# A change to a kernel

A Trainium2 kernel in raw Bass. Each change is traced through the code before it is run; then its result is given, and at the end why.

## The inputs

The reference program's inputs, by name, type and shape:

~~~text
r_x_num: float32 [1024, 13]
r_x_cat: int32 [1024, 26]
L0_rec_bias: float32 [1]
L0_rec_w_num: float32 [13, 1]
L0_rec_lin_cat: float32 [26, 12500, 1]
L0_rec_v_num: float32 [13, 64]
L0_rec_v_cat: float32 [26, 12500, 64]
L0_rec_W1: float32 [1677, 1024]
L0_rec_b1: float32 [1024]
L0_rec_W2: float32 [1024, 512]
L0_rec_b2: float32 [512]
L0_rec_W3: float32 [512, 256]
L0_rec_b3: float32 [256]
L0_rec_Wo: float32 [256, 1]
L0_rec_bo: float32 [1]
~~~

## The kernel

This version passes the check below.

~~~python
from contextlib import ExitStack
import concourse.bass as bass
from concourse import mybir
F32 = mybir.dt.float32
F32R = mybir.dt.float32r
I32 = mybir.dt.int32
ALU = mybir.AluOpType
ACT = mybir.ActivationFunctionType
AX_X = mybir.AxisListType.X
P = 128
BATCH = 1024
TILES = BATCH // P
FIELDS = 26
VOCAB = 12500
K = 64
ROW = K + 1
PAIR = 2 * ROW
N_NUM = 13
H1, H2, H3 = 1024, 512, 256
BANK = 512
HALVES = H1 // BANK
KB = FIELDS // 2
GROUPS = (KB + 1) // 2
BLOCKS = [list(range(2 * g, min(2 * g + 2, KB))) for g in range(GROUPS)]
EARLY = KB - len(BLOCKS[-1])
PART = 32
NUM_K = 3 * PART
C_FM = H1
FM_COLS = ROW + 1
NUM_COLS = C_FM + FM_COLS
Z_FM = H3
Z_SQ = Z_FM + FM_COLS
RAW_SLOTS = 4
W2_CHUNK = H1 // H2
W2_CHUNKS = (H1 // P) // W2_CHUNK
CHUNKS = KB + W2_CHUNKS + 1
IN_FLIGHT = 2
SPLIT_BEFORE = [3, 5, 8, 10, 12, 14, 15, 15, 16, 17, 18]
GATHERED = 16
def deepfm(nc, table, x_cat, x_num, w_num, W1, W2, W3, vectors, out):
    with ExitStack() as ctx:
        def sb(name, shape, dt=F32):
            return ctx.enter_context(nc.sbuf_tensor(name, shape, dt))
        def sem(name):
            return ctx.enter_context(nc.semaphore(name))
        raw = sb("raw", [P, RAW_SLOTS * H1])
        w1_hi = sb("w1_hi", [P, KB, H1], F32R)
        w1_lo = sb("w1_lo", [P, KB, H1], F32R)
        w2_hi = sb("w2_hi", [P, H1 // P, H2], F32R)
        w2_lo = sb("w2_lo", [P, H1 // P, H2], F32R)
        w3_hi = sb("w3_hi", [P, H2 // P, H3], F32R)
        w3_lo = sb("w3_lo", [P, H2 // P, H3], F32R)
        wnum = sb("wnum", [NUM_K, NUM_COLS], F32R)
        vectors_all = sb("vectors_all", [P, H2 + 2 * H3])
        b2, b3, wo = (vectors_all[:, a:b] for a, b in ((0, H2), (H2, H2 + H3), (H2 + H3, H2 + 2 * H3)))
        vnum_sq = sb("vnum_sq", [PART, 1])
        ident = sb("ident", [P, P])
        cat = sb("cat", [P, TILES * FIELDS], I32)
        wrap = sb("wrap", [P, TILES * FIELDS], I32)
        first_row = sb("first_row", [P, TILES * FIELDS], I32)
        rows = [sb(f"rows{p}", [P, FIELDS], I32) for p in range(2)]
        emb = [sb(f"emb{p}", [P, FIELDS * ROW]) for p in range(2)]
        xnum = [sb(f"xnum{p}", [NUM_K, P]) for p in range(2)]
        xnum_r = [sb(f"xnum_r{p}", [NUM_K, P], F32R) for p in range(2)]
        xnum_sq = [sb(f"xnum_sq{p}", [PART, P]) for p in range(2)]
        x_hi = [sb(f"x_hi{s}", [P, 2 * P], F32R) for s in range(2)]
        x_lo = [sb(f"x_lo{s}", [P, 2 * P], F32R) for s in range(2)]
        h = sb("h", [P, H1 + H2])
        h1, h2 = h[:, 0:H1], h[:, H1:]
        hT_hi = [sb(f"hT_hi{s}", [P, BANK], F32R) for s in range(2)]
        hT_lo = [sb(f"hT_lo{s}", [P, BANK], F32R) for s in range(2)]
        pair_sum = sb("pair_sum", [P, PAIR])
        emb_sum = [sb(f"emb_sum{p}", [P, ROW]) for p in range(2)]
        emb_sq = [sb(f"emb_sq{p}", [P, 2]) for p in range(2)]
        total = sb("total", [P, ROW])
        score = sb("score", [P, 4])
        y = sb("y", [P, TILES])
        wnum_raw = emb[1][0:NUM_K, 0:NUM_COLS]
        sq_out_0 = [h[:, :], hT_hi[0][:, 0:P]]
        sq_out = [raw[:, 0:EARLY * P], raw[:, EARLY * P:KB * P]]
        deep_in = raw[:, 2 * H1:2 * H1 + H3]
        deep_out = raw[:, 2 * H1 + H3:2 * H1 + 2 * H3]
        ssq_out = raw[:, 3 * H1:3 * H1 + K]
        acc = [[ctx.enter_context(nc.psum_tensor(f"acc{p}{h}", [P, BANK], F32)) for h in range(HALVES)]
               for p in range(2)]
        xT = [ctx.enter_context(nc.psum_tensor(f"xT{s}", [P, BANK], F32)) for s in range(2)]
        hT = ctx.enter_context(nc.psum_tensor("hT", [P, BANK], F32))
        Z = ctx.enter_context(nc.psum_tensor("Z", [P, BANK], F32))
        cat_loaded = sem("cat_loaded")
        wnum_loaded = sem("wnum_loaded")
        vectors_loaded = sem("vectors_loaded")
        chunk_loaded = [sem(f"chunk_loaded{s}") for s in range(RAW_SLOTS)]
        xnum_loaded = [sem(f"xnum_loaded{p}") for p in range(2)]
        gathered = [[sem(f"gathered{p}{g}") for g in range(GROUPS)] for p in range(2)]
        gather_open = sem("gather_open")
        stored = sem("stored")
        first_row_ready = sem("first_row_ready")
        ident_zero = sem("ident_zero")
        ident_ready = sem("ident_ready")
        rows_step = sem("rows_step")
        rows_ready = sem("rows_ready")
        wnum_round = sem("wnum_round")
        wnum_ready = sem("wnum_ready")
        vnum_sq_ready = sem("vnum_sq_ready")
        w_hi_ready = sem("w_hi_ready")
        w_lo_ready = sem("w_lo_ready")
        xnum_round = sem("xnum_round")
        xnum_ready = sem("xnum_ready")
        x_turned = sem("x_turned")
        x_hi_ready = sem("x_hi_ready")
        x_lo_ready = sem("x_lo_ready")
        x_used = sem("x_used")
        acc_done = [sem(f"acc_done{h}") for h in range(HALVES)]
        h1_taken = [sem(f"h1_taken{h}") for h in range(HALVES)]
        h_turned = sem("h_turned")
        h_hi_ready = sem("h_hi_ready")
        h_lo_ready = sem("h_lo_ready")
        l2_done = sem("l2_done")
        h2_taken = sem("h2_taken")
        l3_done = sem("l3_done")
        fm_done = sem("fm_done")
        z_free = sem("z_free")
        sum_early = sem("sum_early")
        sum_pairs = sem("sum_pairs")
        sum_done = sem("sum_done")
        sq_done = sem("sq_done")
        squares_ready = sem("squares_ready")
        deep_done = sem("deep_done")
        total_ready = sem("total_ready")
        ssq_ready = sem("ssq_ready")
        inter_ready = sem("inter_ready")
        y_ready = sem("y_ready")
        def slot(p, g):
            return (p * GROUPS + g) % 2
        def group_no(t, g):
            return t * GROUPS + g
        def pairs(p, k0, k1):
            return emb[p][:, :].rearrange("b (k e) -> b k e", e=PAIR)[:, k0:k1, :]
        def chunk_slot(j):
            return j % RAW_SLOTS
        def chunk_raw(j):
            return raw[:, chunk_slot(j) * H1:(chunk_slot(j) + 1) * H1]
        def chunk_split(j):
            if j < KB:
                return w1_hi[:, j, :], w1_lo[:, j, :]
            if j < KB + W2_CHUNKS:
                b = (j - KB) * W2_CHUNK
                return [w[:, b:b + W2_CHUNK, :].rearrange("p b n -> p (b n)") for w in (w2_hi, w2_lo)]
            return [w[:, :, :].rearrange("p b n -> p (b n)") for w in (w3_hi, w3_lo)]
        def chunks_before(n):
            return range(SPLIT_BEFORE[n - 1] if n else 0, SPLIT_BEFORE[n]) if n < len(SPLIT_BEFORE) else []
        block = ctx.enter_context(nc.Block())
        @block.sync
        def _(sp):
            sp.dma_start(cat[:, :], x_cat).then_inc(cat_loaded, 16)
            def load_xnum(t, p):
                sp.dma_start(xnum[p][:, :], x_num[:, bass.ds(t * P, P)]).then_inc(xnum_loaded[p], 16)
            def load_chunk(j):
                if j >= IN_FLIGHT:
                    sp.wait_ge(chunk_loaded[chunk_slot(j - IN_FLIGHT)], 16 * ((j - IN_FLIGHT) // RAW_SLOTS + 1))
                if j >= RAW_SLOTS:
                    sp.wait_ge(w_lo_ready, j - RAW_SLOTS + 1)
                if j < KB:
                    src = W1[j * P:(j + 1) * P, :]
                    dst = chunk_raw(j)
                elif j < KB + W2_CHUNKS:
                    b = (j - KB) * W2_CHUNK
                    src = W2.rearrange("(b p) n -> p b n", p=P)[:, b:b + W2_CHUNK, :]
                    dst = chunk_raw(j).rearrange("p (b n) -> p b n", n=H2)
                else:
                    src = W3.rearrange("(b p) n -> p b n", p=P)
                    dst = chunk_raw(j).rearrange("p (b n) -> p b n", n=H3)
                sp.dma_start(dst, src).then_inc(chunk_loaded[chunk_slot(j)], 16)
            sp.dma_start(wnum_raw, w_num).then_inc(wnum_loaded, 16)
            load_xnum(0, 0)
            for j in range(RAW_SLOTS):
                load_chunk(j)
            load_xnum(1, 1)
            for j in range(RAW_SLOTS, CHUNKS):
                load_chunk(j)
            sp.dma_start(vectors_all[:, :], vectors.to_broadcast((P, H2 + 2 * H3))).then_inc(vectors_loaded, 16)
            with sp.Fori(0, (TILES - 2) // 2) as i:
                for p in range(2):
                    sp.wait_ge(xnum_ready, 2 * i + p + 1)
                    load_xnum(2 * i + p + 2, p)
            sp.wait_ge(y_ready, TILES)
            sp.dma_start(out, y[:, :]).then_inc(stored, 16)
            sp.wait_ge(stored, 16)
        @block.gpsimd
        def _(pool):
            pool.iota(first_row[:, :].rearrange("p (t f) -> p t f", f=FIELDS),
                      pattern=[[0, TILES], [VOCAB, FIELDS]], base=0, channel_multiplier=0).then_inc(first_row_ready, 1)
            pool.memset(ident[:, :], 0.0).then_inc(ident_zero, 1)
            pool.wait_ge(ident_zero, 1)
            pool.affine_select(out=ident[:, :], in_=ident[:, :], compare_op=ALU.not_equal, fill=1.0, base=0,
                               pattern=[[-1, P]], channel_multiplier=1).then_inc(ident_ready, 1)
            def gather(t, p):
                pool.wait_ge(rows_ready, t + 1)
                pool.sem_inc(gather_open, 1)
                for f in range(FIELDS):
                    pool.indirect_dma_start(
                        emb[p][:, f * ROW:(f + 1) * ROW], None, table,
                        bass.IndirectOffsetOnAxis(ap=rows[p][:, f:f + 1], axis=0),
                    ).then_inc(gathered[p][f // 4], GATHERED)
            gather(0, 0)
            pool.wait_ge(wnum_ready, 1)
            pool.wait_ge(vnum_sq_ready, 1)
            gather(1, 1)
            with pool.Fori(0, (TILES - 2) // 2) as i:
                for p in range(2):
                    pool.wait_ge(x_turned, group_no(2 * i + p + 1, 0))
                    pool.wait_ge(sum_done, 2 * i + p + 1)
                    pool.wait_ge(sq_done, 2 * i + p + 1)
                    gather(2 * i + p + 2, p)
        @block.tensor
        def _(pe):
            def turn_x(t, p, g, use):
                pe.wait_ge(gathered[p][g], 2 * len(BLOCKS[g]) * GATHERED * use)
                for n, k in enumerate(BLOCKS[g]):
                    mm = pe.transpose(xT[slot(p, g)][:, n * P:(n + 1) * P], pairs(p, k, k + 1)[:, 0, 1:1 + P],
                                      ident[:, :])
                mm.then_inc(x_turned, 1)
            def layer1_num(t, p):
                pe.wait_ge(xnum_ready, t + 1)
                for h in range(HALVES):
                    pe.matmul(acc[p][h][:, :], xnum_r[p][:, :], wnum[:, h * BANK:(h + 1) * BANK],
                              start=True, stop=False)
            def layer1(t, p, g, split_waits=False, between=None):
                s, last = slot(p, g), g == GROUPS - 1
                pe.wait_ge(x_hi_ready, group_no(t, g) + 1)
                for h in range(HALVES):
                    cols = slice(h * BANK, (h + 1) * BANK)
                    for n, k in enumerate(BLOCKS[g]):
                        if split_waits and h == 0:
                            pe.wait_ge(w_lo_ready, k + 1)
                        xh = x_hi[s][:, n * P:(n + 1) * P]
                        pe.matmul(acc[p][h][:, :], xh, w1_hi[:, k, cols], start=False, stop=False)
                        pe.matmul(acc[p][h][:, :], xh, w1_lo[:, k, cols], start=False, stop=False)
                    if h == 0:
                        pe.wait_ge(x_lo_ready, group_no(t, g) + 1)
                    for n, k in enumerate(BLOCKS[g]):
                        mm = pe.matmul(acc[p][h][:, :], x_lo[s][:, n * P:(n + 1) * P], w1_hi[:, k, cols],
                                       start=False, stop=last and k == BLOCKS[g][-1])
                    if last:
                        mm.then_inc(acc_done[h], 1)
                    if h == 0 and between:
                        between()
                if not last:
                    mm.then_inc(x_used, 1)
            def turn_h1(t, half, bank):
                pe.wait_ge(h1_taken[half], t + 1)
                for n in range(BANK // P):
                    mm = pe.transpose(bank[:, n * P:(n + 1) * P], h1[:, half * BANK + n * P:half * BANK + (n + 1) * P],
                                      ident[:, :])
                mm.then_inc(h_turned, 1)
            def layer2(t, ks, bank, c0=0, c1=H2):
                for k in ks:
                    half, n = divmod(k, BANK // P)
                    if k % W2_CHUNK == 0 or k == ks[0]:
                        pe.wait_ge(w_lo_ready, KB + k // W2_CHUNK + 1)
                    if n == 0 or k == ks[0]:
                        pe.wait_ge(h_hi_ready, 3 * t + half + 1)
                    hh = hT_hi[half][:, n * P:(n + 1) * P]
                    pe.matmul(bank[:, 0:c1 - c0], hh, w2_hi[:, k, c0:c1], start=(k == 0), stop=False)
                    pe.matmul(bank[:, 0:c1 - c0], hh, w2_lo[:, k, c0:c1], start=False, stop=False)
                for k in ks:
                    half, n = divmod(k, BANK // P)
                    if n == 0 or k == ks[0]:
                        pe.wait_ge(h_lo_ready, 3 * t + half + 1)
                    mm = pe.matmul(bank[:, 0:c1 - c0], hT_lo[half][:, n * P:(n + 1) * P], w2_hi[:, k, c0:c1],
                                   start=False, stop=(k == H1 // P - 1))
                if ks[-1] == H1 // P - 1:
                    mm.then_inc(l2_done, 1)
            def turn_h2(taken, bank, c0=0, c1=H2):
                pe.wait_ge(h2_taken, taken)
                for n in range((c1 - c0) // P):
                    mm = pe.transpose(bank[:, n * P:(n + 1) * P], h2[:, c0 + n * P:c0 + (n + 1) * P], ident[:, :])
                mm.then_inc(h_turned, 1)
            def fm_numeric(t, p, bank):
                pe.matmul(bank[:, Z_FM:Z_FM + FM_COLS], xnum_r[p][:, :], wnum[:, C_FM:C_FM + FM_COLS],
                          start=True, stop=True)
                pe.matmul(bank[:, Z_SQ:Z_SQ + 1], xnum_sq[p][:, :], vnum_sq[:, :], start=True,
                          stop=True).then_inc(fm_done, 1)
            def layer3(split, ks, hi, lo, bank):
                pe.wait_ge(h_hi_ready, split)
                for n, k in enumerate(ks):
                    pe.matmul(bank[:, 0:H3], hi[:, n * P:(n + 1) * P], w3_hi[:, k, :], start=(k == 0), stop=False)
                    pe.matmul(bank[:, 0:H3], hi[:, n * P:(n + 1) * P], w3_lo[:, k, :], start=False, stop=False)
                pe.wait_ge(h_lo_ready, split)
                for n, k in enumerate(ks):
                    mm = pe.matmul(bank[:, 0:H3], lo[:, n * P:(n + 1) * P], w3_hi[:, k, :], start=False,
                                   stop=(k == H2 // P - 1))
                if ks[-1] == H2 // P - 1:
                    mm.then_inc(l3_done, 1)
            def tile(t, p, use, first=False):
                turn_x(t, p, 0, use)
                if first:
                    pe.wait_ge(wnum_ready, 1)
                    pe.wait_ge(vnum_sq_ready, 1)
                layer1_num(t, p)
                if not first:
                    turn_h1(t - 1, 0, hT)
                for g in range(GROUPS):
                    if not first:
                        if g == 1:
                            pe.wait_ge(h_lo_ready, 3 * (t - 1) + 1)
                            turn_h1(t - 1, 1, hT)
                            pe.wait_ge(z_free, t)
                            layer2(t - 1, [0, 1, 2], Z)
                        if g == 2:
                            layer2(t - 1, [3, 4, 5], Z)
                        if g == 3:
                            layer2(t - 1, [6, 7], Z)
                        if g == 4:
                            turn_h2(t, hT)
                        if g == 5:
                            fm_numeric(t - 1, 1 - p, Z)
                            pe.wait_ge(w_lo_ready, CHUNKS)
                            layer3(3 * t, range(H2 // P), hT_hi[0], hT_lo[0], Z)
                    if g < GROUPS - 1:
                        layer1(t, p, g, first, lambda: turn_x(t, p, g + 1, use))
                    else:
                        layer1(t, p, g, first)
            pe.wait_ge(ident_ready, 1)
            tile(0, 0, 1, first=True)
            with pe.Fori(0, (TILES - 2) // 2) as i:
                tile(2 * i + 1, 1, i + 1)
                tile(2 * i + 2, 0, i + 2)
            t, p = TILES - 1, (TILES - 1) % 2
            tile(t, p, TILES // 2)
            fm_numeric(t, p, acc[1 - p][1])
            turn_h1(t, 0, hT)
            turn_h1(t, 1, xT[0])
            layer2(t, range(H1 // P), acc[1 - p][0], 0, H2 // 2)
            layer2(t, range(H1 // P // 2), acc[p][0], H2 // 2, H2)
            turn_h2(t + 1, xT[1], 0, H2 // 2)
            layer2(t, range(H1 // P // 2, H1 // P), acc[p][0], H2 // 2, H2)
            pe.wait_ge(z_free, t + 1)
            layer3(3 * (t + 1), [0, 1], x_hi[0], x_lo[0], Z)
            turn_h2(t + 2, hT, H2 // 2, H2)
            layer3(3 * (t + 1) + 1, [2, 3], x_hi[1], x_lo[1], Z)
        @block.scalar
        def _(act):
            def split_hi(j):
                act.wait_ge(chunk_loaded[chunk_slot(j)], 16 * (j // RAW_SLOTS + 1))
                act.activation(chunk_split(j)[0], chunk_raw(j), ACT.Copy).then_inc(w_hi_ready, 1)
            def x_part(t, p, g, first=False):
                s, n = slot(p, g), len(BLOCKS[g]) * P
                act.wait_ge(x_turned, group_no(t, g) + 1)
                if g >= 2:
                    act.wait_ge(x_used, x_uses(t, g - 2))
                elif not first:
                    if g == 0:
                        act.wait_ge(x_used, x_uses(t - 1, GROUPS - 2))
                    else:
                        act.wait_ge(acc_done[1], t)
                act.activation(x_hi[s][:, 0:n], xT[s][:, 0:n], ACT.Copy).then_inc(x_hi_ready, 1)
            def x_uses(t, g):
                return t * (GROUPS - 1) + g + 1
            def take_h1(t, p):
                act.wait_ge(acc_done[0], t + 1)
                act.activation(h1[:, 0:BANK], acc[p][0][:, :], ACT.Copy).then_inc(h1_taken[0], 1)
            def h_part(turned, bank, hi):
                act.wait_ge(h_turned, turned)
                act.activation(hi, bank, ACT.Relu).then_inc(h_hi_ready, 1)
            def squares(p, n, out=sq_out):
                k0, k1 = [(0, EARLY), (EARLY, KB)][n]
                op = act.activation(out[n].rearrange("b (k e) -> b k e", e=P),
                                    pairs(p, k0, k1)[:, :, 1:1 + P], ACT.Square, accum_out=emb_sq[p][:, n:n + 1])
                if n == 1:
                    op.then_inc(sq_done, 1)
            def tile(t, p, first=False):
                def split_chunks(n):
                    if first:
                        for j in chunks_before(GROUPS + n):
                            split_hi(j)
                take_h1(t - 1, 1 - p)
                split_chunks(0)
                x_part(t, p, 0)
                h_part(3 * t - 2, hT[:, :], hT_hi[0][:, :])
                split_chunks(1)
                x_part(t, p, 1)
                h_part(3 * t - 1, hT[:, :], hT_hi[1][:, :])
                split_chunks(2)
                x_part(t, p, 2)
                split_chunks(3)
                x_part(t, p, 3)
                x_part(t, p, 4)
                h_part(3 * t, hT[:, :], hT_hi[0][:, :])
                x_part(t, p, 5)
                if first:
                    act.wait_ge(w_lo_ready, CHUNKS)
                else:
                    act.wait_ge(squares_ready, t - 1)
                squares(p, 0)
                x_part(t, p, 6)
                squares(p, 1)
            act.wait_ge(wnum_loaded, 16)
            act.activation(wnum[:, :], wnum_raw, ACT.Copy).then_inc(wnum_round, 1)
            for g in range(GROUPS):
                for j in chunks_before(g):
                    split_hi(j)
                if g == GROUPS - 1:
                    squares(0, 0, sq_out_0)
                x_part(0, 0, g, first=True)
            squares(0, 1, sq_out_0)
            tile(1, 1, first=True)
            with act.Fori(0, (TILES - 2) // 2) as i:
                for p in range(2):
                    tile(2 * i + 2 + p, p)
            t, p = TILES - 1, (TILES - 1) % 2
            take_h1(t, p)
            h_part(3 * t + 1, hT[:, :], hT_hi[0][:, :])
            h_part(3 * t + 2, xT[0][:, :], hT_hi[1][:, :])
            for half in range(2):
                h_part(3 * t + 3 + half, [xT[1], hT][half][:, 0:H2 // 2], x_hi[half][:, :])
        @block.vector
        def _(dve):
            def row_numbers(a, b, out, done, n):
                dve.tensor_scalar(wrap[:, a:b], cat[:, a:b], 0.0, float(VOCAB), ALU.is_lt,
                                  ALU.mult).then_inc(rows_step, 1)
                dve.wait_ge(rows_step, 2 * n + 1)
                dve.scalar_tensor_tensor(out=cat[:, a:b], in0=cat[:, a:b], scalar=float(VOCAB - 1), in1=wrap[:, a:b],
                                         op0=ALU.min, op1=ALU.add).then_inc(rows_step, 1)
                dve.wait_ge(rows_step, 2 * n + 2)
                dve.scalar_tensor_tensor(out=out, in0=cat[:, a:b], scalar=0.0, in1=first_row[:, a:b],
                                         op0=ALU.max, op1=ALU.add).then_inc(done, 1)
            def split_wnum():
                dve.wait_ge(wnum_loaded, 16)
                dve.scalar_tensor_tensor(out=total[0:PART, 0:K], in0=wnum_raw[0:PART, C_FM:C_FM + K], scalar=1.0,
                                         in1=wnum_raw[0:PART, C_FM:C_FM + K], op0=ALU.mult, op1=ALU.mult,
                                         accum_out=vnum_sq[:, :]).then_inc(vnum_sq_ready, 1)
                dve.wait_ge(wnum_round, 1)
                dve.tensor_tensor(wnum[2 * PART:NUM_K, :], wnum_raw[2 * PART:NUM_K, :],
                                  wnum[2 * PART:NUM_K, :].bitcast(F32), ALU.subtract).then_inc(wnum_ready, 1)
            def split_xnum(t, p, use):
                dve.wait_ge(xnum_loaded[p], 16 * use)
                dve.tensor_copy(xnum_r[p][:, :], xnum[p][:, :]).then_inc(xnum_round, 1)
                dve.tensor_tensor(xnum_sq[p][:, :], xnum[p][0:PART, :], xnum[p][0:PART, :], ALU.mult)
                dve.wait_ge(xnum_round, t + 1)
                dve.tensor_tensor(xnum_r[p][PART:2 * PART, :], xnum[p][PART:2 * PART, :],
                                  xnum_r[p][PART:2 * PART, :].bitcast(F32), ALU.subtract).then_inc(xnum_ready, 1)
            def split_lo(j):
                hi, lo = chunk_split(j)
                dve.wait_ge(w_hi_ready, j + 1)
                dve.tensor_tensor(lo, chunk_raw(j), hi.bitcast(F32), ALU.subtract).then_inc(w_lo_ready, 1)
            def take_rows(t, p):
                dve.tensor_copy(rows[p][:, :], cat[:, bass.ds(t * FIELDS, FIELDS)]).then_inc(rows_ready, 1)
            def x_part(t, p, g):
                s, n = slot(p, g), len(BLOCKS[g]) * P
                dve.wait_ge(x_hi_ready, group_no(t, g) + 1)
                dve.tensor_tensor(x_lo[s][:, 0:n], xT[s][:, 0:n], x_hi[s][:, 0:n].bitcast(F32),
                                  ALU.subtract).then_inc(x_lo_ready, 1)
            def take_h1(t, p):
                dve.wait_ge(acc_done[1], t + 1)
                dve.tensor_copy(h1[:, BANK:H1], acc[p][1][:, :]).then_inc(h1_taken[1], 1)
            def take_h2(l2, bank, c0=0, c1=H2):
                dve.wait_ge(l2_done, l2)
                dve.tensor_tensor(h2[:, c0:c1], bank[:, 0:c1 - c0], b2[:, c0:c1], ALU.add).then_inc(h2_taken, 1)
            def h_part(split, bank, hi, lo):
                dve.wait_ge(h_hi_ready, split)
                dve.scalar_tensor_tensor(out=lo, in0=bank, scalar=0.0, in1=hi.bitcast(F32),
                                         op0=ALU.max, op1=ALU.subtract).then_inc(h_lo_ready, 1)
            def sum_most(p):
                dve.tensor_reduce(pair_sum[:, :], pairs(p, 0, EARLY).rearrange("b k e -> b e k"), AX_X,
                                  ALU.add).then_inc(sum_early, 1)
            def sum_rest(t, p):
                dve.wait_ge(sum_early, t + 1)
                dve.tensor_tensor(pair_sum[:, :], pair_sum[:, :], pairs(p, KB - 1, KB)[:, 0, :],
                                  ALU.add).then_inc(sum_pairs, 1)
                dve.wait_ge(sum_pairs, t + 1)
                dve.tensor_tensor(emb_sum[p][:, 0:K], pair_sum[:, 1:1 + K], pair_sum[:, 1 + K:1 + 2 * K], ALU.add)
                dve.tensor_tensor(emb_sum[p][:, K:ROW], pair_sum[:, 0:1], pair_sum[:, PAIR - 1:PAIR],
                                  ALU.add).then_inc(sum_done, 1)
            def fm_read(t, p, bank):
                dve.wait_ge(fm_done, t + 1)
                dve.wait_ge(sum_done, t + 1)
                dve.tensor_tensor(total[:, :], emb_sum[p][:, :], bank[:, Z_FM:Z_FM + ROW], ALU.add).then_inc(total_ready, 1)
                dve.wait_ge(sq_done, t + 1)
                dve.scalar_tensor_tensor(out=score[:, 2:3], in0=bank[:, Z_SQ:Z_SQ + 1], scalar=emb_sq[p][:, 0:1],
                                         in1=emb_sq[p][:, 1:2], op0=ALU.add, op1=ALU.add).then_inc(squares_ready, 1)
            def deep_read(t):
                dve.wait_ge(l3_done, t + 1)
                dve.tensor_tensor(deep_in, Z[:, 0:H3], b3, ALU.add).then_inc(z_free, 1)
            def fm_score(t):
                dve.wait_ge(total_ready, t + 1)
                dve.scalar_tensor_tensor(out=ssq_out, in0=total[:, 0:K], scalar=1.0, in1=total[:, 0:K], op0=ALU.mult,
                                         op1=ALU.mult, accum_out=score[:, 0:1]).then_inc(ssq_ready, 1)
                dve.wait_ge(squares_ready, t + 1)
                dve.wait_ge(ssq_ready, t + 1)
                dve.tensor_scalar(score[:, 3:4], score[:, 0:1], score[:, 2:3], 0.5, ALU.subtract,
                                  ALU.mult).then_inc(inter_ready, 1)
            def deep_score(t):
                dve.wait_ge(z_free, t + 2)
                dve.scalar_tensor_tensor(out=deep_out, in0=deep_in, scalar=0.0, in1=wo, op0=ALU.max,
                                         op1=ALU.mult, accum_out=score[:, 1:2]).then_inc(deep_done, 1)
                dve.wait_ge(deep_done, t + 1)
                dve.wait_ge(inter_ready, t + 1)
                dve.scalar_tensor_tensor(out=y[:, bass.ds(t, 1)], in0=score[:, 3:4], scalar=total[:, K:ROW],
                                         in1=score[:, 1:2], op0=ALU.add, op1=ALU.add).then_inc(y_ready, 1)
            def tile(t, p, use, first=False):
                staging = not isinstance(use, int) or use > 0
                def split_chunks(n):
                    if first:
                        for j in chunks_before(GROUPS + n):
                            split_lo(j)
                take_h1(t - 1, 1 - p)
                split_chunks(0)
                x_part(t, p, 0)
                h_part(3 * t - 2, hT[:, :], hT_hi[0][:, :], hT_lo[0][:, :])
                split_chunks(1)
                if not first:
                    fm_read(t - 2, p, Z)
                    deep_read(t - 2)
                x_part(t, p, 1)
                h_part(3 * t - 1, hT[:, :], hT_hi[1][:, :], hT_lo[1][:, :])
                if not first:
                    fm_score(t - 2)
                    deep_score(t - 2)
                else:
                    sum_most(1 - p)
                    sum_rest(t - 1, 1 - p)
                split_chunks(2)
                x_part(t, p, 2)
                split_chunks(3)
                x_part(t, p, 3)
                if first:
                    dve.wait_ge(vectors_loaded, 16)
                take_h2(t, Z)
                x_part(t, p, 4)
                h_part(3 * t, hT[:, :], hT_hi[0][:, :], hT_lo[0][:, :])
                x_part(t, p, 5)
                sum_most(p)
                if staging:
                    stage_next(t + 1, 1 - p, use)
                x_part(t, p, 6)
                sum_rest(t, p)
            def stage_next(t, p, use):
                dve.wait_ge(l3_done, t - 1)
                split_xnum(t, p, use)
            dve.wait_ge(cat_loaded, 16)
            dve.wait_ge(first_row_ready, 1)
            row_numbers(0, FIELDS, rows[0][:, :], rows_ready, 0)
            row_numbers(FIELDS, TILES * FIELDS, cat[:, FIELDS:], rows_step, 1)
            dve.wait_ge(rows_step, 5)
            take_rows(1, 1)
            split_wnum()
            split_xnum(0, 0, 1)
            for g in range(GROUPS):
                for j in chunks_before(g):
                    split_lo(j)
                if g == GROUPS - 1:
                    split_xnum(1, 1, 1)
                x_part(0, 0, g)
            dve.memset(score[:, :], 0.0).then_inc(z_free, 1)
            take_rows(2, 0)
            tile(1, 1, 2, first=True)
            with dve.Fori(0, (TILES - 4) // 2) as i:
                for p in range(2):
                    t = 2 * i + 2 + p
                    take_rows(t + 1, 1 - p)
                    tile(t, p, i + 2 + p)
            t = TILES - 2
            take_rows(t + 1, 1)
            tile(t, 0, TILES // 2)
            t, p = TILES - 1, (TILES - 1) % 2
            tile(t, p, 0)
            take_h1(t, p)
            h_part(3 * t + 1, hT[:, :], hT_hi[0][:, :], hT_lo[0][:, :])
            h_part(3 * t + 2, xT[0][:, :], hT_hi[1][:, :], hT_lo[1][:, :])
            fm_read(t - 1, 1 - p, Z)
            deep_read(t - 1)
            fm_score(t - 1)
            deep_score(t - 1)
            dve.wait_ge(y_ready, t)
            fm_read(t, p, acc[1 - p][1])
            fm_score(t)
            for half in range(2):
                take_h2(t + 1 + half, [acc[1 - p][0], acc[p][0]][half], half * H2 // 2, (half + 1) * H2 // 2)
                h_part(3 * t + 3 + half, [xT[1], hT][half][:, 0:H2 // 2], x_hi[half][:, :], x_lo[half][:, :])
            deep_read(t)
            deep_score(t)
def kernel(r_x_num, r_x_cat, L0_rec_bias, L0_rec_w_num, L0_rec_lin_cat, L0_rec_v_num, L0_rec_v_cat, L0_rec_W1,
           L0_rec_b1, L0_rec_W2, L0_rec_b2, L0_rec_W3, L0_rec_b3, L0_rec_Wo, L0_rec_bo):
    import numpy as np
    import concourse.bacc as bacc
    from concourse.bass_utils import run_bass_kernel_spmd as run
    table = np.empty((FIELDS, VOCAB, ROW), np.float32)
    table[0::2, :, 0:1], table[0::2, :, 1:] = np.asarray(L0_rec_lin_cat)[0::2], np.asarray(L0_rec_v_cat)[0::2]
    table[1::2, :, :K], table[1::2, :, K:] = np.asarray(L0_rec_v_cat)[1::2], np.asarray(L0_rec_lin_cat)[1::2]
    table = table.reshape(FIELDS * VOCAB, ROW)
    x_part = np.zeros((PART, BATCH), np.float32)
    x_part[:N_NUM] = np.asarray(r_x_num).reshape(P, TILES, N_NUM).transpose(2, 1, 0).reshape(N_NUM, BATCH)
    x_part[N_NUM:N_NUM + 2] = 1.0
    w_part = np.zeros((PART, NUM_COLS), np.float32)
    w_part[:N_NUM, :H1] = np.asarray(L0_rec_W1)[:N_NUM]
    w_part[N_NUM, :H1] = np.asarray(L0_rec_b1)
    w_part[:N_NUM, C_FM:C_FM + K] = np.asarray(L0_rec_v_num)
    w_part[:N_NUM, C_FM + K] = np.asarray(L0_rec_w_num)[:, 0]
    w_part[N_NUM, C_FM + K] = np.asarray(L0_rec_bias)[0]
    w_part[N_NUM + 1, C_FM + K] = np.asarray(L0_rec_bo)[0]
    arrays = {
        "table": table,
        "x_cat": np.asarray(r_x_cat).reshape(P, TILES * FIELDS),
        "x_num": np.concatenate([x_part] * 3),
        "w_num": np.concatenate([w_part] * 3),
        "W1": np.asarray(L0_rec_W1)[N_NUM:],
        "W2": np.asarray(L0_rec_W2),
        "W3": np.asarray(L0_rec_W3),
        "vectors": np.concatenate([np.asarray(a).reshape(-1) for a in (L0_rec_b2, L0_rec_b3, L0_rec_Wo)]).reshape(1, -1),
    }
    nc = bacc.Bacc("TRN2", target_bir_lowering=False, num_devices=1)
    arrays = {f"in_{name}": np.ascontiguousarray(a) for name, a in arrays.items()}
    args = [nc.dram_tensor(name, a.shape, mybir.dt.from_np(a.dtype), kind="ExternalInput").ap()
            for name, a in arrays.items()]
    out = nc.dram_tensor("out", (P, TILES), F32, kind="ExternalOutput").ap()
    deepfm(nc, *args, out)
    return run(nc, [arrays], core_ids=[0]).results[0]["out"].reshape(BATCH, 1)
~~~

## The check

Each version is built for the chip and then run in the instruction-level simulator with its race detector on. The run must end, and the outputs must be finite and agree with the reference within bounds. A version can fail by a data race, a semaphore race, a deadlock, NaN or inf, wrong values, a read of memory that it has not written, or a refusal by the build. The simulator fills memory that was never written with NaN and refuses most reads of bytes that still belong to an earlier tile.

## Change 1, to the kernel above

~~~diff
--- before.py
+++ after.py
@@ -22,7 +22,6 @@
 KB = FIELDS // 2
 GROUPS = (KB + 1) // 2
 BLOCKS = [list(range(2 * g, min(2 * g + 2, KB))) for g in range(GROUPS)]
-EARLY = KB - len(BLOCKS[-1])
 PART = 32
 NUM_K = 3 * PART
 C_FM = H1
@@ -70,14 +69,13 @@
         hT_hi = [sb(f"hT_hi{s}", [P, BANK], F32R) for s in range(2)]
         hT_lo = [sb(f"hT_lo{s}", [P, BANK], F32R) for s in range(2)]
         pair_sum = sb("pair_sum", [P, PAIR])
-        emb_sum = [sb(f"emb_sum{p}", [P, ROW]) for p in range(2)]
-        emb_sq = [sb(f"emb_sq{p}", [P, 2]) for p in range(2)]
+        emb_sum = sb("emb_sum", [P, ROW])
+        emb_sq = sb("emb_sq", [P, 1])
         total = sb("total", [P, ROW])
         score = sb("score", [P, 4])
         y = sb("y", [P, TILES])
         wnum_raw = emb[1][0:NUM_K, 0:NUM_COLS]
-        sq_out_0 = [h[:, :], hT_hi[0][:, 0:P]]
-        sq_out = [raw[:, 0:EARLY * P], raw[:, EARLY * P:KB * P]]
+        sq_out = raw[:, 0:KB * P]
         deep_in = raw[:, 2 * H1:2 * H1 + H3]
         deep_out = raw[:, 2 * H1 + H3:2 * H1 + 2 * H3]
         ssq_out = raw[:, 3 * H1:3 * H1 + K]
@@ -120,7 +118,6 @@
         l3_done = sem("l3_done")
         fm_done = sem("fm_done")
         z_free = sem("z_free")
-        sum_early = sem("sum_early")
         sum_pairs = sem("sum_pairs")
         sum_done = sem("sum_done")
         sq_done = sem("sq_done")
@@ -253,7 +250,7 @@
                     mm = pe.transpose(bank[:, n * P:(n + 1) * P], h1[:, half * BANK + n * P:half * BANK + (n + 1) * P],
                                       ident[:, :])
                 mm.then_inc(h_turned, 1)
-            def layer2(t, ks, bank, c0=0, c1=H2):
+            def layer2(t, ks, bank, c0=0, c1=H2, between=None):
                 for k in ks:
                     half, n = divmod(k, BANK // P)
                     if k % W2_CHUNK == 0 or k == ks[0]:
@@ -263,6 +260,8 @@
                     hh = hT_hi[half][:, n * P:(n + 1) * P]
                     pe.matmul(bank[:, 0:c1 - c0], hh, w2_hi[:, k, c0:c1], start=(k == 0), stop=False)
                     pe.matmul(bank[:, 0:c1 - c0], hh, w2_lo[:, k, c0:c1], start=False, stop=False)
+                if between:
+                    between()
                 for k in ks:
                     half, n = divmod(k, BANK // P)
                     if n == 0 or k == ks[0]:
@@ -293,27 +292,25 @@
                 if ks[-1] == H2 // P - 1:
                     mm.then_inc(l3_done, 1)
             def tile(t, p, use, first=False):
-                turn_x(t, p, 0, use)
                 if first:
+                    turn_x(t, p, 0, use)
                     pe.wait_ge(wnum_ready, 1)
                     pe.wait_ge(vnum_sq_ready, 1)
                 layer1_num(t, p)
                 if not first:
                     turn_h1(t - 1, 0, hT)
+                    turn_h1(t - 1, 1, xT[slot(p, 1)])
+                    pe.wait_ge(z_free, t)
+                    layer2(t - 1, [0, 1, 2], Z, between=lambda: turn_x(t, p, 0, use))
                 for g in range(GROUPS):
                     if not first:
+                        if g == 0:
+                            layer2(t - 1, [3, 4, 5], Z)
                         if g == 1:
-                            pe.wait_ge(h_lo_ready, 3 * (t - 1) + 1)
-                            turn_h1(t - 1, 1, hT)
-                            pe.wait_ge(z_free, t)
-                            layer2(t - 1, [0, 1, 2], Z)
+                            layer2(t - 1, [6, 7], Z)
                         if g == 2:
-                            layer2(t - 1, [3, 4, 5], Z)
+                            turn_h2(t, hT)
                         if g == 3:
-                            layer2(t - 1, [6, 7], Z)
-                        if g == 4:
-                            turn_h2(t, hT)
-                        if g == 5:
                             fm_numeric(t - 1, 1 - p, Z)
                             pe.wait_ge(w_lo_ready, CHUNKS)
                             layer3(3 * t, range(H2 // P), hT_hi[0], hT_lo[0], Z)
@@ -363,47 +360,40 @@
             def h_part(turned, bank, hi):
                 act.wait_ge(h_turned, turned)
                 act.activation(hi, bank, ACT.Relu).then_inc(h_hi_ready, 1)
-            def squares(p, n, out=sq_out):
-                k0, k1 = [(0, EARLY), (EARLY, KB)][n]
-                op = act.activation(out[n].rearrange("b (k e) -> b k e", e=P),
-                                    pairs(p, k0, k1)[:, :, 1:1 + P], ACT.Square, accum_out=emb_sq[p][:, n:n + 1])
-                if n == 1:
-                    op.then_inc(sq_done, 1)
+            def squares(p):
+                act.activation(sq_out.rearrange("b (k e) -> b k e", e=P), pairs(p, 0, KB)[:, :, 1:1 + P],
+                               ACT.Square, accum_out=emb_sq[:, :]).then_inc(sq_done, 1)
             def tile(t, p, first=False):
                 def split_chunks(n):
                     if first:
                         for j in chunks_before(GROUPS + n):
                             split_hi(j)
                 take_h1(t - 1, 1 - p)
+                h_part(3 * t - 2, hT[:, :], hT_hi[0][:, :])
+                h_part(3 * t - 1, xT[slot(p, 1)][:, :], hT_hi[1][:, :])
                 split_chunks(0)
                 x_part(t, p, 0)
-                h_part(3 * t - 2, hT[:, :], hT_hi[0][:, :])
                 split_chunks(1)
                 x_part(t, p, 1)
-                h_part(3 * t - 1, hT[:, :], hT_hi[1][:, :])
                 split_chunks(2)
                 x_part(t, p, 2)
+                h_part(3 * t, hT[:, :], hT_hi[0][:, :])
                 split_chunks(3)
                 x_part(t, p, 3)
-                x_part(t, p, 4)
-                h_part(3 * t, hT[:, :], hT_hi[0][:, :])
-                x_part(t, p, 5)
                 if first:
                     act.wait_ge(w_lo_ready, CHUNKS)
                 else:
                     act.wait_ge(squares_ready, t - 1)
-                squares(p, 0)
+                squares(1 - p)
+                x_part(t, p, 4)
+                x_part(t, p, 5)
                 x_part(t, p, 6)
-                squares(p, 1)
             act.wait_ge(wnum_loaded, 16)
             act.activation(wnum[:, :], wnum_raw, ACT.Copy).then_inc(wnum_round, 1)
             for g in range(GROUPS):
                 for j in chunks_before(g):
                     split_hi(j)
-                if g == GROUPS - 1:
-                    squares(0, 0, sq_out_0)
                 x_part(0, 0, g, first=True)
-            squares(0, 1, sq_out_0)
             tile(1, 1, first=True)
             with act.Fori(0, (TILES - 2) // 2) as i:
                 for p in range(2):
@@ -412,6 +402,8 @@
             take_h1(t, p)
             h_part(3 * t + 1, hT[:, :], hT_hi[0][:, :])
             h_part(3 * t + 2, xT[0][:, :], hT_hi[1][:, :])
+            act.wait_ge(squares_ready, t)
+            squares(p)
             for half in range(2):
                 h_part(3 * t + 3 + half, [xT[1], hT][half][:, 0:H2 // 2], x_hi[half][:, :])
         @block.vector
@@ -461,24 +453,20 @@
                 dve.wait_ge(h_hi_ready, split)
                 dve.scalar_tensor_tensor(out=lo, in0=bank, scalar=0.0, in1=hi.bitcast(F32),
                                          op0=ALU.max, op1=ALU.subtract).then_inc(h_lo_ready, 1)
-            def sum_most(p):
-                dve.tensor_reduce(pair_sum[:, :], pairs(p, 0, EARLY).rearrange("b k e -> b e k"), AX_X,
-                                  ALU.add).then_inc(sum_early, 1)
-            def sum_rest(t, p):
-                dve.wait_ge(sum_early, t + 1)
-                dve.tensor_tensor(pair_sum[:, :], pair_sum[:, :], pairs(p, KB - 1, KB)[:, 0, :],
+            def sum_fields(t, p):
+                dve.tensor_reduce(pair_sum[:, :], pairs(p, 0, KB).rearrange("b k e -> b e k"), AX_X,
                                   ALU.add).then_inc(sum_pairs, 1)
                 dve.wait_ge(sum_pairs, t + 1)
-                dve.tensor_tensor(emb_sum[p][:, 0:K], pair_sum[:, 1:1 + K], pair_sum[:, 1 + K:1 + 2 * K], ALU.add)
-                dve.tensor_tensor(emb_sum[p][:, K:ROW], pair_sum[:, 0:1], pair_sum[:, PAIR - 1:PAIR],
+                dve.tensor_tensor(emb_sum[:, 0:K], pair_sum[:, 1:1 + K], pair_sum[:, 1 + K:1 + 2 * K], ALU.add)
+                dve.tensor_tensor(emb_sum[:, K:ROW], pair_sum[:, 0:1], pair_sum[:, PAIR - 1:PAIR],
                                   ALU.add).then_inc(sum_done, 1)
-            def fm_read(t, p, bank):
+            def fm_read(t, bank):
                 dve.wait_ge(fm_done, t + 1)
                 dve.wait_ge(sum_done, t + 1)
-                dve.tensor_tensor(total[:, :], emb_sum[p][:, :], bank[:, Z_FM:Z_FM + ROW], ALU.add).then_inc(total_ready, 1)
+                dve.tensor_tensor(total[:, :], emb_sum[:, :], bank[:, Z_FM:Z_FM + ROW], ALU.add).then_inc(total_ready, 1)
                 dve.wait_ge(sq_done, t + 1)
-                dve.scalar_tensor_tensor(out=score[:, 2:3], in0=bank[:, Z_SQ:Z_SQ + 1], scalar=emb_sq[p][:, 0:1],
-                                         in1=emb_sq[p][:, 1:2], op0=ALU.add, op1=ALU.add).then_inc(squares_ready, 1)
+                dve.tensor_tensor(score[:, 2:3], bank[:, Z_SQ:Z_SQ + 1], emb_sq[:, :],
+                                  ALU.add).then_inc(squares_ready, 1)
             def deep_read(t):
                 dve.wait_ge(l3_done, t + 1)
                 dve.tensor_tensor(deep_in, Z[:, 0:H3], b3, ALU.add).then_inc(z_free, 1)
@@ -505,36 +493,30 @@
                         for j in chunks_before(GROUPS + n):
                             split_lo(j)
                 take_h1(t - 1, 1 - p)
+                h_part(3 * t - 2, hT[:, :], hT_hi[0][:, :], hT_lo[0][:, :])
+                h_part(3 * t - 1, xT[slot(p, 1)][:, :], hT_hi[1][:, :], hT_lo[1][:, :])
                 split_chunks(0)
                 x_part(t, p, 0)
-                h_part(3 * t - 2, hT[:, :], hT_hi[0][:, :], hT_lo[0][:, :])
                 split_chunks(1)
-                if not first:
-                    fm_read(t - 2, p, Z)
-                    deep_read(t - 2)
                 x_part(t, p, 1)
-                h_part(3 * t - 1, hT[:, :], hT_hi[1][:, :], hT_lo[1][:, :])
-                if not first:
-                    fm_score(t - 2)
-                    deep_score(t - 2)
-                else:
-                    sum_most(1 - p)
-                    sum_rest(t - 1, 1 - p)
-                split_chunks(2)
-                x_part(t, p, 2)
-                split_chunks(3)
-                x_part(t, p, 3)
                 if first:
                     dve.wait_ge(vectors_loaded, 16)
                 take_h2(t, Z)
+                split_chunks(2)
+                x_part(t, p, 2)
+                h_part(3 * t, hT[:, :], hT_hi[0][:, :], hT_lo[0][:, :])
+                split_chunks(3)
+                x_part(t, p, 3)
+                sum_fields(t - 1, 1 - p)
                 x_part(t, p, 4)
-                h_part(3 * t, hT[:, :], hT_hi[0][:, :], hT_lo[0][:, :])
+                fm_read(t - 1, Z)
+                deep_read(t - 1)
+                fm_score(t - 1)
+                deep_score(t - 1)
                 x_part(t, p, 5)
-                sum_most(p)
                 if staging:
                     stage_next(t + 1, 1 - p, use)
                 x_part(t, p, 6)
-                sum_rest(t, p)
             def stage_next(t, p, use):
                 dve.wait_ge(l3_done, t - 1)
                 split_xnum(t, p, use)
@@ -568,12 +550,8 @@
             take_h1(t, p)
             h_part(3 * t + 1, hT[:, :], hT_hi[0][:, :], hT_lo[0][:, :])
             h_part(3 * t + 2, xT[0][:, :], hT_hi[1][:, :], hT_lo[1][:, :])
-            fm_read(t - 1, 1 - p, Z)
-            deep_read(t - 1)
-            fm_score(t - 1)
-            deep_score(t - 1)
-            dve.wait_ge(y_ready, t)
-            fm_read(t, p, acc[1 - p][1])
+            sum_fields(t, p)
+            fm_read(t, acc[1 - p][1])
             fm_score(t)
             for half in range(2):
                 take_h2(t + 1 + half, [acc[1 - p][0], acc[p][0]][half], half * H2 // 2, (half + 1) * H2 // 2)
~~~

### Trace

1. The diff, in order.
 - Constants: `EARLY` is dropped. `SPLIT_BEFORE`, `CHUNKS` and `W2_CHUNK` are untouched.
 - SBUF: `emb_sum` and `emb_sq` become single, `emb_sq` is `[P, 1]`, `sq_out` becomes `raw[:, 0:KB * P]`, and `sq_out_0` goes.
 - Semaphore `sum_early` goes.
 - PE: `layer2` gains `between`. In `tile`, `turn_h1(t - 1, 1, ...)` goes to bank `xT[slot(p, 1)]`, `turn_x(t, p, 0)` moves into layer2 of [0, 1, 2], [3, 4, 5] moves to g 0, [6, 7] to g 1, `turn_h2` to g 2, layer 3 to g 3.
 - ACT: one `squares(1 - p)` for the previous tile. Both h1 `h_part`s move ahead of `x_part(t, p, 0)`, and the third goes after group 2.
 - DVE: `sum_fields` replaces two helpers, `fm_read` loses `p`, `take_h2` moves to just after `x_part(t, p, 1)`, and the scoring of t - 1 follows group 4.
 - Tails: ACT adds `squares(p)`, DVE adds `sum_fields(t, p)`.

2. Is `xT[slot(p, 1)]` free when h1's second half is turned into it? `slot(1, 1)` = 8 % 2 = 0, and tile 0's group 6 used `slot(0, 6)` = 0. For p = 0, `slot(0, 1)` = 1 and `slot(1, 6)` = 13 % 2 = 1. So the bank last held group 6 of the previous tile. PE's own `pe.wait_ge(x_lo_ready, group_no(t, g) + 1)` in that group's `layer1` covers DVE's read, and `x_hi_ready` covers ACT's. Closed.

3. Can `turn_x(t, p, 1)` overwrite that bank while h1 is still being read? It runs as `between` of `layer1(t, p, 0)`. Before it, `layer2(t - 1, [3, 4, 5], Z)` reaches k = 4, where half = 1 and n = 0, so it waits for `h_hi_ready` and then `h_lo_ready` at 3(t-1)+2. Those are the counts of the two readers, `h_part(3 * t - 1, ...)`. Closed. Group 0 goes to the other bank, last used by group 5, whose `x_lo_ready` PE has also met.

4. `h_turned` counts: per tile half 0, half 1, h2, against ACT's waits 3t-2, 3t-1, 3t in the same order. They agree.

5. Start of tile 1, weight chunks. KB = 13, W2_CHUNKS = 4, so chunks 13 to 16 are W2 and 17 is W3; CHUNKS = 18. With `SPLIT_BEFORE = [3, 5, 8, 10, 12, 14, 15, 15, 16, 17, 18]`, tile 0 splits chunks 0 to 14, leaving `w_lo_ready` = 15. In tile 1, `split_chunks(0)` is `chunks_before(7)` = range(15, 15), empty. `split_chunks(1)` is chunk 15, `split_chunks(2)` chunk 16, `split_chunks(3)` chunk 17.

6. PE, tile 1. `layer2(0, [0, 1, 2], Z)` asks `KB + k // W2_CHUNK + 1`: 14 at k = 0, 15 at k = 2. Met by tile 0. `turn_x(1, 1, 0)` then lets ACT and DVE do group 0. At g 0, [3, 4, 5] asks 15 at k = 3 and 16 at k = 4. DVE runs `split_chunks(1)` after group 0, with nothing blocked in front of it, so 16 arrives. `layer1(1, 1, 0)` runs and turns group 1.

7. PE at g 1: `layer2(t - 1, [6, 7], Z)`. For k = 6, `k % W2_CHUNK == 0` holds, so the wait is `w_lo_ready` >= 13 + 3 + 1 = 17. That is the increment of `split_lo(16)`. Where is it on DVE's queue? The new order in `tile` is `split_chunks(1)`, `x_part(t, p, 1)`, `dve.wait_ge(vectors_loaded, 16)`, `take_h2(t, Z)`, `split_chunks(2)`. So chunk 16 is split only after `take_h2`.

8. `take_h2(1, Z)` begins with `dve.wait_ge(l2_done, l2)`, l2 = 1. The only increment of `l2_done` so far possible is under `if ks[-1] == H1 // P - 1: mm.then_inc(l2_done, 1)`, which belongs to [6, 7], the call PE has not been able to begin. PE waits at 17 with the semaphore at 16; DVE waits at 1 with `l2_done` at 0. Could another engine raise either? `w_lo_ready` is incremented only in DVE's `split_lo`, and `l2_done` only by PE. Neither can move.

9. Does anything stop the engines before that point? ACT reaches `split_hi(16)` and then blocks in `x_part(1, 1, 2)`, since group 2 is turned inside `layer1(t, p, 1)`, after the blocked call. SP's load of chunk 17 needs `w_lo_ready` 14, and the vectors load follows, so `vectors_loaded` arrives and does not matter. Pool waits on `x_turned` 7 and on `sum_done` 1, which `sum_fields` would give only later on DVE. The passing order had [6, 7] at g 3 and `take_h2` after `split_chunks(3)`, which is why the same table of chunks served it.

10. Remaining places, briefly. `sq_out` is columns 0 to 1663 of `raw`, below `deep_in` at 2048, and the first use waits for `w_lo_ready` 18. `emb_sq` single: rewriting waits for `squares_ready` t - 1, which counts the earlier read. The new `tensor_tensor` in `fm_read` has one PSUM input and one SBUF input, which the Trainium skill on PSUM allows (at most one tensor input from PSUM). SBUF shrinks.

11. Weighing: the accesses run before the stall close in steps 2 to 4. The cycle in steps 7 and 8 follows from fixed program order on PE and DVE in tile 1, holds on every schedule, and precedes the new squares and sums. The forecast is that instructions wait on each other for ever: PE for the split of W2's last chunk, DVE for layer 2's end.

Verdict before the run: it deadlocks (chance of passing: 2 in 100).

### Result

The version deadlocked.

~~~text
DeadlockException: Deadlock detected!
simulate(): machine quiescent with 15 timeline(s) still parked — deadlock:
  Core 0: DVE waits for PE, PE waits for DVE.
  The program has branches, so an instruction said to be still to come may never run.
  Core 0: DVE is stuck at I-1695 (TensorTensor, kernel.py:451): l2_done (Sem148) is 0 and must be >= 1. PE I-720 (Matmult, kernel.py:269) would add 1, but co
~~~

## Trying a fix

Steps 7 and 8 found this fault: DVE's I-1695 is `take_h2` with `l2_done` at 0, and PE's I-720 would add the 1. The message is cut after "but co". Chunk 16 must be split before `take_h2`; ACT already does its half there.

~~~diff
--- before.py
+++ after.py
@@ -502,6 +502,6 @@
                 if first:
                     dve.wait_ge(vectors_loaded, 16)
+                split_chunks(2)
                 take_h2(t, Z)
-                split_chunks(2)
                 x_part(t, p, 2)
                 h_part(3 * t, hT[:, :], hT_hi[0][:, :], hT_lo[0][:, :])
~~~

With `split_chunks(2)` first, DVE needs only `w_hi_ready` 17, which ACT gives after group 1, so `w_lo_ready` reaches 17 and [6, 7] can raise `l2_done`. Chunk 17 is split before DVE waits for layer 3, so 18 arrives too. The vectors load needs only chunk 17's load, released at 14. The remaining risk is a race in the moved squares, sums or scoring, never reached before; their waits recount closed. Chance of passing: 88 in 100.

The patched version passed the check.

The pass confirms that the cycle is gone and that no second fault hid behind it in the simulator; the patched version was not run on a chip. The patch cures the fault: chunk 16 is split ahead of the wait. In tile 1 alone, `take_h2` now comes after that split; the change is otherwise kept. Raising the 16 in `SPLIT_BEFORE` to 17, which puts chunk 16 in `split_chunks(1)`, would by the same count also end the cycle; that was not run.

## Why change 1 failed

The rule comes from the code: the vector and tensor queues keep program order at their waits, so the two hang when each stands at a wait whose missing increment comes only from work queued behind the other's wait. Before the change, every chunk of W2 was split ahead of `take_h2`.

A chip would hang as well (not run); the Trainium skill on hangs names an unsatisfiable set of semaphore waits as a cause.

The trace in hindsight. The verdict was right, and by the real cause. Steps 5 to 8 decided it, and their counts hold.

The patched version's pass shows that the accesses closed in steps 2, 3 and 10 raise no complaint in the simulator. No second fault was named.

To carry over. When a wait is moved earlier on a queue, follow the step that it waits for back through the other queues: every count which that step needs from the moved wait's own queue must be raised ahead of the new position. For `take_h2` in tile 1, that means comparing the highest chunk count that layer 2 waits for with the chunks split before it.
